# A change to a kernel

A Trainium2 kernel in Tile for eight cores. Each change is traced through the code before it is run; then its result is given, and at the end why.

## The inputs

From the reference program:

~~~python
kernel_name = 'mk_sandwich_d2_jaxref_r8_bbb123'
~~~

The reference program's inputs, by name, type and shape, before any split over the cores:

~~~text
L0_attn_x: bfloat16 [8, 512, 128]
L0_attn_wq: bfloat16 [128, 128]
L0_attn_bq: bfloat16 [128]
L0_attn_wk: bfloat16 [128, 128]
L0_attn_bk: bfloat16 [128]
L0_attn_wv: bfloat16 [128, 128]
L0_attn_bv: bfloat16 [128]
L0_attn_wo: bfloat16 [128, 128]
L0_attn_bo: bfloat16 [128]
L0_ffn_W_fc: bfloat16 [512, 128]
L0_ffn_ln_w: bfloat16 [512]
L0_ffn_ln_b: bfloat16 [512]
L0_ffn_W_proj: bfloat16 [128, 512]
L1_attn_Wq: bfloat16 [16, 128, 64]
L1_attn_Wk: bfloat16 [16, 128, 64]
L1_attn_Wv: bfloat16 [16, 128, 64]
L1_attn_Wo: bfloat16 [1024, 128]
L1_attn_gamma: bfloat16 [128]
L1_attn_beta: bfloat16 [128]
L1_ffn_Wq: bfloat16 [128, 128]
L1_ffn_bq: bfloat16 [128]
L1_ffn_Wk: bfloat16 [128, 128]
L1_ffn_bk: bfloat16 [128]
L1_ffn_Wv: bfloat16 [128, 128]
L1_ffn_bv: bfloat16 [128]
L1_ffn_Wo: bfloat16 [128, 128]
L1_ffn_bo: bfloat16 [128]
L1_ffn_router_w: bfloat16 [128, 1]
L1_ffn_router_b: bfloat16 [1]
L1_ffn_W1: bfloat16 [4, 128, 512]
L1_ffn_b1: bfloat16 [4, 512]
L1_ffn_W2: bfloat16 [4, 512, 128]
L1_ffn_b2: bfloat16 [4, 128]
L1_ffn_ln1_g: bfloat16 [128]
L1_ffn_ln1_b: bfloat16 [128]
L1_ffn_ln2_g: bfloat16 [128]
L1_ffn_ln2_b: bfloat16 [128]
~~~

## The kernel

This version passes the check below. Parts that the changes do not touch are left out, as marked.

~~~python
from concourse import mybir
import concourse.bass as bass
dt = mybir.dt
A = mybir.AluOpType
F = mybir.ActivationFunctionType
ET = mybir.EngineType
X = mybir.AxisListType.X
BF = dt.bfloat16
FP = dt.float32
NT = 4
SC8 = 8.0 ** -0.5
SC64 = 0.125
# ... lines 13 to 15 left out
LAT = {"A": (80, 152, 180, 174), "V": (152, 127, 155, 155), "P": (89, 75, 100, 250), "E": (197, 196, 200, 30)}
# ... lines 17 to 22 left out
def V(d, n=False):
    return ("op", "V", d, n, None)
def PL(d, n=False):
    return ("op", "P", d, n, None)
def PE(d, n=False, w=1.0):
    return ("op", "E", d, n, w)
def AC(d, n=False, tab=None):
    return ("op", "A", d, n, tab)
# ... lines 31 to 36 left out
class Order:
# ... lines 38 to 47 left out
        self.free = {"A": 0.0, "V": 0.0, "P": 0.0, "E": 0.0}
        self.ev = {}
# ... lines 50 to 52 left out
    def add(self, gen, name):
        t = Task(gen, self.prio(name))
        t.name = name
        self.tasks.append(t)
        self.resume(t, None)
# ... lines 58 to 73 left out
    def settle(self, force):
        moved = True
        while moved:
            moved = False
            for t in sorted(self.tasks, key=lambda t: t.prio):
                r = t.req
                while r is not None and t in self.tasks:
                    k = r[0]
                    if k == "wait":
# ... lines 83 to 137 left out
    def run(self):
        while self.tasks:
# ... lines 140 to 177 left out
            done = tuple(fin + x for x in LAT[e])
# ... lines 179 to 181 left out
class Net:
# ... lines 183 to 186 left out
        self.c, self.w, self.s, self.bp, self.pt = pools
        self.banks = banks
        self.k = 0
    def load(self):
        nc, c, ins = self.nc, self.c, self.ins
        W = self.W = {}
        xr = ins["L0_attn_x"].rearrange("b (t p) d -> p (b t) d", p=128)
        self.xin = [c.tile([128, 128], BF, name=f"xin{t}") for t in range(NT)]
        def ld(key, shape, src, eng=None):
# ... lines 196 to 198 left out
        def col(key, name, eng=None):
            ld(key, [128, 1], ins[name].rearrange("(p o) -> p o", o=1), eng)
        def bc(key, name, n):
# ... lines 202 to 204 left out
            ld(key, [128, n], src.rearrange("(o n) -> o n", o=1).broadcast_to([128, n]))
        for t in range(2):
            nc.sync.dma_start(out=self.xin[t][:], in_=xr[:, t, :])
        for k in "kqv":
            ld("w" + k, [128, 128], ins["L0_attn_w" + k][:, :])
        bc("bv", "L0_attn_bv", 128)
        for t in (2, 3):
            nc.sync.dma_start(out=self.xin[t][:], in_=xr[:, t, :])
        self.late_bias = lambda: (col("bk", "L0_attn_bk", nc.gpsimd), col("bq", "L0_attn_bq", nc.gpsimd))
        ld("wfc", [128, 4, 128], ins["L0_ffn_W_fc"].rearrange("(c p) d -> p c d", p=128))
# ... lines 215 to 218 left out
        self.brow, self.bsrc = {}, []
        for key, name, n in (("bo", "L0_attn_bo", 128), ("b2o", "L1_ffn_bo", 128), ("b2", "L1_ffn_b2", 512), ("b1", "L1_ffn_b1", 2048)):
# ... lines 221 to 223 left out
            self.bsrc.append((ro, n, src.rearrange("(o n) -> o n", o=1)))
            self.brow[key] = self.bz[:, ro:ro + n]
            ro += n
        self.ld, self.col, self.bc = ld, col, bc
    def load_late(self):
# ... lines 229 to 232 left out
        for k in "qkv":
            ld("w1" + k, [128, 16, 64], ins["L1_attn_W" + k].rearrange("h d e -> d h e"))
# ... lines 235 to 246 left out
        ld("W1", [128, 4, 512], ins["L1_ffn_W1"].rearrange("e d f -> d e f"))
        ld("W2", [128, 16, 128], ins["L1_ffn_W2"].rearrange("e (c p) d -> p (e c) d", p=128))
    def rows(self):
        for ro, n, src in self.bsrc:
            self.nc.sync.dma_start(out=self.bz[0:1, ro:ro + n], in_=src)
    def alloc_consts(self):
        c = self.c
        self.sts = [c.tile([128, 9], FP, name=f"st{i}") for i in range(20)]
        self.sti = [0, 0]
        self.nhalf = c.tile([128, 1], FP, name="nhalf")
        self.idf = c.tile([128, 128], FP, name="idf")
        self.idb = c.tile([128, 128], BF, name="idb")
        self.hm = c.tile([128, 16, 128], BF, name="hm")
        self.ones = c.tile([128, 128], BF, name="ones")
# ... lines 261 to 266 stand in the diff
        self.rbf = c.tile([128, 1], FP, name="rbf")
        self.warm = c.tile([128, 1], FP, name="warm")
        self.av = [c.tile([128, 16, 9], BF, name=f"ava{t}") for t in range(NT)]
        self.bv = [c.tile([128, 16, 65], BF, name=f"bva{t}") for t in range(NT)]
        self.cv = [c.tile([128, 16, 9], BF, name=f"cva{t}") for t in range(NT)]
    def consts_v(self):
        nc = self.nc
        yield V(60, True)
        nc.vector.memset(self.nhalf[:], -0.5)
        yield ("set", "nh")
        yield V(300)
        nc.vector.memset(self.zer[:], 0.0)
        yield ("set", "zer")
        for i in range(20):
            yield from self.st_init(i)
        yield ("set", "st")
        yield ("set", "st2")
        for t in range(NT):
            yield V(60, True)
            nc.vector.memset(self.av[t][:, :, 8:9], 1.0)
        yield ("set", "av")
        yield V(200, True)
        nc.vector.memset(self.ones[:], 1.0)
        yield ("wait", ["h1"])
        for i in range(2):
            yield AC(950, True)
            nc.scalar.activation(out=self.hm[:, 8 * i:8 * i + 8, :], in_=self.h1[:, 8 * i:8 * i + 8].unsqueeze(2).broadcast_to([128, 8, 128]), func=F.Copy)
        yield ("sync",)
        yield ("set", "hm")
    def st_init(self, i):
        nc, st = self.nc, self.sts[i]
        yield V(60, True)
        nc.vector.memset(st[:, 6:8], 0.0)
        yield V(60, True)
        nc.vector.memset(st[:, 8:9], 128 * (1e-3 if i >= 16 else 1e-5))
    def table(self):
        yield ("wait", ["nh"])
        yield AC(1500)
        self.nc.scalar.activation(out=self.warm[:], in_=self.nhalf[:], func=F.Exp)
    def consts_p(self):
        nc, c = self.nc, self.c
        yield PL(200)
        nc.gpsimd.memset(self.idf[:], 1.0)
        yield PL(200)
        nc.gpsimd.affine_select(out=self.idf[:], in_=self.idf[:], pattern=[[1, 128]], compare_op=A.is_equal,
                                fill=0.0, base=0, channel_multiplier=-1)
        yield PL(180)
        nc.gpsimd.tensor_copy(out=self.idb[:], in_=self.idf[:])
        yield ("set", "id")
        h1 = self.h1 = c.tile([128, 16], FP, name="h1")
        yield PL(1000)
        self.late_bias()
        yield PL(60)
        nc.gpsimd.memset(h1[:], 1.0)
        yield PL(100)
        nc.gpsimd.affine_select(out=h1[:], in_=h1[:], pattern=[[-8, 16]], compare_op=A.is_ge,
                                fill=0.0, base=0, channel_multiplier=1)
        yield PL(100)
        nc.gpsimd.affine_select(out=h1[:], in_=h1[:], pattern=[[8, 16]], compare_op=A.is_ge,
                                fill=0.0, base=7, channel_multiplier=-1)
# ... lines 327 to 330 left out
        nc.gpsimd.affine_select(out=self.mask[:].rearrange("p (h q) -> p h q", h=4), in_=self.mask[:].rearrange("p (h q) -> p h q", h=4),
                                pattern=[[0, 4], [1, 128]], compare_op=A.is_ge, fill=-1e30, base=0, channel_multiplier=-1)
# ... lines 333 to 353 left out
        yield ("wait", ["c0"])
        yield PL(124)
        nc.gpsimd.tensor_copy(out=self.rbf[:], in_=self.W["rb"][:])
    def ffn_weights(self):
        nc, c, W = self.nc, self.c, self.W
        self.q = {}
        yield ("wait", ["id", "fw", "late"])
        for key in ("wfc", "wpj"):
            if key == "wpj":
                yield ("wait", ["a3"])
# ... lines 364 to 385 left out
            bk = yield ("bank", "M")
            pb = bk[:].bitcast(BF)
# ... lines 388 to 409 left out
        ps = yield ("bank", "M")
# ... lines 411 to 413 left out
        for k in range(4):
            nc.tensor.matmul(out=ps[:, 128:256], lhsT=lbb[:, k, :], rhs=self.q["wpj"][:, k, :], start=(k == 0), stop=(k == 3),
                             skip_group_check=True)
# ... lines 417 to 420 left out
    def copy(self, out, src, n, bf=False):
        e = yield ("any", {"V": 65 + n * (0.52 if bf else 1.04), "A": 52 + n / 1.2})
        if e == "V":
            self.nc.vector.tensor_copy(out=out, in_=src)
        else:
            self.nc.scalar.activation(out=out, in_=src, func=F.Copy)
# ... lines 427 to 432 left out
    def stats(self, src, eps, nodep=False):
        nc, s = self.nc, self.s
        if eps == 1e-3:
            st = self.sts[16 + self.sti[1] % 4]
            self.sti[1] += 1
        else:
            st = self.sts[self.sti[0] % 16]
            self.sti[0] += 1
        yield V(202)
        nc.vector.bn_stats(out=st[:, 0:6], in_=src)
        mv = s.tile([128, 2], FP, name="mv")
        yield V(78)
        nc.vector.bn_aggr(out=mv[:], in_=st[:])
        r = yield from self.rstd(mv[:, 1:2], nodep)
        return mv[:, 0:1], r
# ... lines 448 to 452 left out
    def norm(self, out, src, m, r):
        e = yield ("any", {"V": 256, "P": 763})
        (self.nc.vector if e == "V" else self.nc.gpsimd).tensor_scalar(out=out, in0=src, scalar1=m, scalar2=r, op0=A.subtract, op1=A.mult)
# ... lines 456 to 469 left out
    def transpose_b(self, src_bf, name):
        nc = self.nc
        bk = yield ("bank", "M")
        pb = bk[:].bitcast(BF)
# ... lines 474 to 479 left out
    def transpose_f(self, src, name):
        nc = self.nc
        bk = yield ("bank", "M")
# ... lines 483 to 488 left out
    def qkv8(self, xT, pre, t):
        nc, W = self.nc, self.W
# ... lines 491 to 493 left out
        ps = yield ("bank", "M")
# ... lines 495 to 503 left out
        self.qkv[(pre, t)] = (qm, kT, va)
        for i in range(2):
            e = yield ("any", {"V": 602, "P": 2214})
            (nc.vector if e == "V" else nc.gpsimd).tensor_tensor(out=qm[:, 8 * i:8 * i + 8, :], in0=qb[:].unsqueeze(1).broadcast_to([128, 8, 128]),
                                                                 in1=self.hm[:, 8 * i:8 * i + 8, :], op=A.mult)
# ... lines 509 to 513 left out
    def opener(self, key, waits):
        yield ("wait", waits)
        self.o[key] = yield ("bank", "O")
        self.fresh_o.add(key)
        yield ("set", f"open{key}")
    def opened(self, key):
        yield ("wait", [f"open{key}"])
        return self.o[key]
    def begins(self, key):
        if key in self.fresh_o:
            self.fresh_o.remove(key)
            return True
        return False
    def unit8(self, ok, off, q, k, r, diag, waits, vk, done):
        nc = self.nc
        yield ("wait", waits)
        pt = yield ("slot",)
        sp = yield ("bank", "S")
# ... lines 532 to 543 left out
        yield ("wait", [f"{vk}"])
        o = yield from self.opened(ok)
        yield PE(300, w=0.25)
# ... lines 547 to 552 left out
    def finish8(self, o, off, rzo):
        nc = self.nc
        ov = o[:, off:off + 144].rearrange("p (h e) -> p h e", e=9)
        rz = self.rz[:, rzo:rzo + 16]
        yield V(165)
        nc.vector.reciprocal(out=rz.unsqueeze(2), in_=ov[:, :, 8:9])
        at = self.s.tile([128, 128], BF, name="at")
# ... lines 560 to 563 left out
    def project8(self, at, wo, bias, res):
        nc = self.nc
        ps = yield ("bank", "M")
        pb = ps[:].bitcast(BF)
        yield PE(107)
        nc.tensor.transpose(out=pb[:, 512:640], in_=at[:], identity=self.idb[:])
        aT = self.w.tile([128, 128], BF, name="aT" + str(self.nk()))
# ... lines 571 to 580 left out
    def l0_pre(self, t):
        yield ("wait", ["st", f"x{t}"])
# ... lines 583 to 586 left out
        yield ("wait", ["id"])
        xT = yield from self.transpose_b(xn[:], f"xTa{t}")
        yield ("wait", ["hm", "av"])
        yield from self.qkv8(xT, "a", t)
        yield ("set", f"a{t}")
    def l0_post(self, t):
        nc = self.nc
        yield ("wait", [f"A{t}.{j}.{r}" for j in range(t + 1) for r in range(2)])
        o, off = self.o[("a", t // 3)], 144 * (t % 3)
        yield ("wait", ["st2"])
        at = yield from self.finish8(o, off, t * 16)
        yield ("set", f"fa{t}")
        if t >= 2:
            yield ("wait", [f"fa{k}" for k in range(3 * (t // 3), t + 1)])
            yield ("free", "O", o)
        ps = yield from self.project8(at, self.W["wo"], self.brow["bo"], None)
        self.x1[t] = yield from self.resid_ln((self.xin[t][:], None), ps[:, 0:128], f"x1_{t}")
        yield ("free", "M", ps)
        x1 = self.x1[t][0]
        m, r = yield from self.stats(x1, 1e-5)
        xn = self.s.tile([128, 128], BF, name="xnb")
        yield from self.norm(xn[:], x1, m, r)
        self.fT[t] = yield from self.transpose_b(xn[:], f"fT{t}")
        yield ("set", f"gp{t}")
    def l0_gelu(self, ts):
        nc = self.nc
        yield ("wait", [f"gp{t}" for t in ts] + ["wfc"])
        ps = yield ("bank", "S")
        for i, t in enumerate(ts):
            yield PE(428, True)
            for k in range(4):
                nc.tensor.matmul(out=ps[:, i * 512 + k * 128:i * 512 + (k + 1) * 128], lhsT=self.q["wfc"][:, k, :], rhs=self.fT[t][:], start=True, stop=True)
# ... lines 619 to 621 left out
        yield AC(52 + n * 427, False, "G")
        nc.scalar.activation(out=g[:].rearrange("p n a b -> p (n a b)"), in_=ps[:, 0:n * 512], func=F.Gelu)
        yield ("free", "S", ps)
        for i, t in enumerate(ts):
            self.g[t] = g[:, i]
            yield ("set", f"g{t}")
    def l0_ffn(self, t):
        nc, s = self.nc, self.s
        yield ("wait", [f"g{t}", "ffw"])
        g = self.g[t]
        ps = yield ("bank", "M")
        yield PE(430, True)
        for k in range(4):
            nc.tensor.matmul(out=ps[:, 0:129], lhsT=g[:, k, :], rhs=self.wps[:, k, :], start=(k == 0), stop=(k == 3))
        g2 = self.bp.tile([128, 4, 128], BF, name="g2")
        yield V(330)
        nc.vector.tensor_tensor(out=g2[:], in0=g, in1=g, op=A.mult)
        nm = s.tile([128, 1], FP, name="nm")
        yield V(70, True)
        nc.vector.tensor_scalar(out=nm[:], in0=ps[:, 128:129], scalar1=-1.0 / 512, scalar2=None, op0=A.mult)
        yield PE(110)
        for k in range(4):
            nc.tensor.matmul(out=ps[:, 129:130], lhsT=g2[:, k, :], rhs=self.ones[:, 0:1], start=False, stop=(k == 3), skip_group_check=True)
        e2 = s.tile([128, 1], FP, name="e2")
        yield V(70)
        nc.vector.tensor_scalar(out=e2[:], in0=ps[:, 129:130], scalar1=1.0 / 512, scalar2=1e-5, op0=A.mult, op1=A.add)
        var = s.tile([128, 1], FP, name="var")
        yield V(130)
        nc.vector.scalar_tensor_tensor(out=var[:], in0=nm[:], scalar=nm[:, 0:1], in1=e2[:], op0=A.mult, op1=A.subtract, reverse1=True)
        t1 = s.tile([128, 128], FP, name="t1")
        yield V(263, True)
        nc.vector.scalar_tensor_tensor(out=t1[:], in0=self.u, scalar=nm[:, 0:1], in1=ps[:, 0:128], op0=A.mult, op1=A.add)
        r = yield from self.rstd(var[:])
        yield ("sync",)
        yield ("free", "M", ps)
        y = s.tile([128, 128], FP, name="y")
        yield V(263)
        nc.vector.scalar_tensor_tensor(out=y[:], in0=t1[:], scalar=r, in1=self.bb, op0=A.mult, op1=A.add)
        self.x2[t] = yield from self.resid_ln(self.x1[t], y[:], f"x2_{t}")
        W = self.W
        m, r = yield from self.stats(self.x2[t][0], 1e-5)
        xn = self.w.tile([128, 128], FP, name=f"xn3_{t}")
        yield from self.norm(xn[:], self.x2[t][0], m, r)
        self.xn3[t] = xn
# ... lines 666 to 748 stand in the diff
                sch.add(self.safe64(t, hq, done[hq][0]), done[hq][0])
# ... lines 750 to 758 stand in the diff
        sch.add(self.l1_post(t), f"l1_post{t}")
    def l1_norm(self, t, hq, waits):
        nc = self.nc
        yield ("wait", waits)
        o = self.o[("b", t, hq)]
        at = self.at1[t]
        ov = o[:, 0:260].rearrange("p (h e) -> p h e", e=65)
        rzo = 64 + t * 16 + hq * 4
        rz = self.rz[:, rzo:rzo + 4]
        yield V(100)
        nc.vector.reciprocal(out=rz.unsqueeze(2), in_=ov[:, :, 64:65])
        yield V(335)
        nc.vector.tensor_tensor(out=at[:, hq * 4:hq * 4 + 4, :], in0=ov[:, :, 0:64],
                                in1=rz.unsqueeze(2).broadcast_to([128, 4, 64]), op=A.mult)
        yield ("free", "O", o)
        yield ("set", f"N{t}.{hq}")
    def l1_post(self, t):
        nc, s, W = self.nc, self.s, self.W
        av = self.at1[t][:].rearrange("p h e -> p (h e)")
        ps = aT = None
        for hf in range(2):
            yield ("wait", [f"N{t}.{2 * hf}", f"N{t}.{2 * hf + 1}"])
            bk = yield ("bank", "M")
            pb = bk[:].bitcast(BF)
# ... lines 783 to 789 stand in the diff
                ps = yield ("bank", "M")
                yield PE(427)
                nc.tensor.matmul(out=ps[:, 0:128], lhsT=self.idf[:], rhs=self.xn3[t][:], start=True, stop=False)
            yield PE(428)
            for k in range(4):
                nc.tensor.matmul(out=ps[:, 0:128], lhsT=aT[:, k * 128:(k + 1) * 128], rhs=W["w1o"][:, hf * 4 + k, :], start=False, stop=(hf == 1 and k == 3))
        y = ps[:, 0:128]
        z = yield from self.affine(y, 1e-3, W["gam"][:], W["bet"][:], "z")
        yield ("free", "M", ps)
        self.x3[t] = yield from self.resid_ln(self.x2[t], z[:], f"x3_{t}")
        m, r = yield from self.stats(self.x3[t][0], 1e-5)
        xn = self.w.tile([128, 128], FP, name=f"xn4_{t}")
        yield from self.norm(xn[:], self.x3[t][0], m, r)
        u3 = self.w.tile([128, 128], FP, name=f"u3_{t}")
        yield PL(430, True)
        nc.gpsimd.tensor_scalar(out=u3[:], in0=self.x3[t][0], scalar1=self.x3[t][1], scalar2=None, op0=A.subtract)
        self.u3[t] = u3
        self.xn4[t] = xn
        xT = yield from self.transpose_f(xn[:], f"xT4{t}")
        yield from self.qkv8(xT, "c", t)
        yield ("set", f"c{t}")
    def affine(self, y, eps, g, b, name):
        nc, s = self.nc, self.s
        m, r = yield from self.stats(y, eps, True)
        t1 = s.tile([128, 128], FP, name="t1")
        yield V(263)
        nc.vector.scalar_tensor_tensor(out=t1[:], in0=y, scalar=m, in1=g, op0=A.subtract, op1=A.mult)
# ... lines 817 to 819 left out
        nc.vector.scalar_tensor_tensor(out=z[:], in0=t1[:], scalar=r, in1=b, op0=A.mult, op1=A.add)
        return z
    def l2_post(self, t):
        nc, s, W = self.nc, self.s, self.W
        yield ("wait", [f"C{t}.{j}.{r}" for j in range(4) for r in range(2)])
        o, off = self.o[("c", t // 3)], 144 * (t % 3)
        at = yield from self.finish8(o, off, 128 + t * 16)
        yield ("set", f"rz{t}")
        ps = yield from self.project8(at, W["w2o"], self.brow["b2o"], self.xn4[t][:])
        xp = yield from self.affine(ps[:, 0:128], 1e-5, W["ln1_g"][:], W["ln1_b"][:], "xp")
        yield ("free", "M", ps)
        xT = yield from self.transpose_f(xp[:], f"xT5{t}")
        self.xT5[t] = xT
        self.xp[t] = xp
# ... lines 834 to 848 stand in the diff
            nc.scalar.activation(out=hv, in_=sp[:, 0:512], func=F.Relu)
        else:
            nc.vector.tensor_scalar(out=hv, in0=sp[:, 0:512], scalar1=0.0, scalar2=None, op0=A.max)
        yield ("free", "X", sp)
        yield ("set", f"h{t}.{e}")
    def l2_fin(self, t, res):
        nc, s, W = self.nc, self.s, self.W
        yield ("wait", [f"h{t}.{e}" for e in range(4)])
        ps = yield ("bank", "M")
        yield PE(2140)
        nc.tensor.matmul(out=ps[:], lhsT=self.e0[:], rhs=self.brow["b2"], start=True, stop=False, skip_group_check=True)
        for ec in range(16):
            e = ec // 4
            nc.tensor.matmul(out=ps[:, e * 128:(e + 1) * 128], lhsT=self.h[(t, e)][:, ec % 4, :], rhs=W["W2"][:, ec, :], start=False, stop=(ec % 4 == 3), skip_group_check=True)
        yield ("wait", [f"oh{t}"])
        oh = self.oh[t]
        acc = self.xp[t]
        for e in range(4):
            nx = s.tile([128, 128], FP, name="acc")
            yield V(263)
            nc.vector.scalar_tensor_tensor(out=nx[:], in0=ps[:, e * 128:(e + 1) * 128], scalar=oh[:, e:e + 1], in1=acc[:], op0=A.mult, op1=A.add)
# ... lines 870 to 886 stand in the diff
                                       scalar=self.rbf[:, 0:1], accum_out=key[:])
        ki = s.tile([128, 1], dt.int32, name="ki")
        gt = s.tile([128, 1], FP, name="gt")
        fl = s.tile([128, 1], dt.int32, name="fl")
        ef = s.tile([128, 1], FP, name="ef")
        for i in range(5):
            e = (yield ("any", {"V": 69, "P": 90})) if i == 4 else (yield V(69))
            eng = nc.gpsimd if e == "P" else nc.vector
            if i == 0:
                eng.tensor_copy(out=ki[:], in_=key[:])
            elif i == 1:
                eng.tensor_tensor(out=gt[:], in0=ki[:], in1=key[:], op=A.is_gt)
            elif i == 2:
                eng.tensor_tensor(out=fl[:], in0=ki[:], in1=gt[:], op=A.subtract)
            elif i == 3:
                eng.tensor_scalar(out=fl[:], in0=fl[:], scalar1=3, scalar2=None, op0=A.bitwise_and)
            else:
                eng.tensor_copy(out=ef[:], in_=fl[:])
        oh = s.tile([128, 4], FP, name="oh")
        yield V(131)
        nc.vector.tensor_scalar(out=oh[:], in0=self.io4[:], scalar1=ef[:, 0:1], scalar2=None, op0=A.is_equal)
        self.oh[t] = oh
        yield ("set", f"oh{t}")
# ... lines 910 to 916 stand in the diff
        nc, s = self.nc, self.s
        yield ("wait", [f"rz{t}" for t in range(NT)])
        mx = s.tile([128, 1], FP, name="gmx")
        yield V(270)
        nc.vector.tensor_reduce(out=mx[:], in_=self.rz[:], axis=X, op=A.max)
        mn = s.tile([128, 1], FP, name="gmn")
        yield V(270)
        nc.vector.tensor_reduce(out=mn[:], in_=self.rz[:], axis=X, op=A.min)
        b1 = s.tile([128, 1], FP, name="gb1")
        yield V(69)
        nc.vector.tensor_scalar(out=b1[:], in0=mx[:], scalar1=Z_HI, scalar2=None, op0=A.is_gt)
        b2 = s.tile([128, 1], FP, name="gb2")
# ... lines 929 to 932 left out
        nc.vector.tensor_tensor(out=bad[:], in0=b1[:], in1=b2[:], op=A.add)
        ps = yield ("bank", "M")
        yield PE(60)
        nc.tensor.matmul(out=ps[0:1, 0:1], lhsT=bad[:], rhs=self.onef[:, 0:1], start=True, stop=True)
        yield V(69)
        nc.vector.tensor_scalar(out=res[0:1, 128:129], in0=ps[0:1, 0:1], scalar1=1.0, scalar2=None, op0=A.min)
        yield ("free", "M", ps)
    def safe_head(self, key, o, col, w, lhsT, rhs, va, diag, scale):
        nc, s = self.nc, self.s
        n = len(rhs)
        slot = yield ("slot",)
        sp = yield ("bank", "S")
        pt = slot[:].rearrange("p a b -> p (a b)")
        yield PE(107 * n)
        for j in range(n):
            nc.tensor.matmul(out=sp[:, j * 128:j * 128 + 128], lhsT=lhsT, rhs=rhs[j], start=True, stop=True)
        sf = self.bp.tile([128, 512], FP, name="sf")
        yield V(600)
        nc.vector.tensor_copy(out=sf[:, 0:n * 128], in_=sp[:, 0:n * 128])
        if diag:
            yield PL(300)
            nc.gpsimd.affine_select(out=sf[:, n * 128 - 128:n * 128], in_=sf[:, n * 128 - 128:n * 128], pattern=[[-1, 128]],
                                    compare_op=A.is_ge, fill=-3e38, base=0, channel_multiplier=1)
        mx = s.tile([128, 1], FP, name="smx")
        yield V(600)
        nc.vector.tensor_reduce(out=mx[:], in_=sf[:, 0:n * 128], axis=X, op=A.max)
        nb = s.tile([128, 1], FP, name="snb")
        yield V(69)
        nc.vector.tensor_scalar(out=nb[:], in0=mx[:], scalar1=-scale, scalar2=None, op0=A.mult)
        yield AC(478, False, "E")
        nc.scalar.activation(out=pt[:, 0:n * 128], in_=sf[:, 0:n * 128], func=F.Exp, scale=scale, bias=nb[:, 0:1])
        pb = sp[:].bitcast(BF)
        yield PE(107 * n)
        for j in range(n):
            nc.tensor.transpose(out=pb[:, 1024 + j * 128:1152 + j * 128], in_=pt[:, j * 128:j * 128 + 128], identity=self.idb[:])
        yield V(300)
        nc.vector.tensor_copy(out=pt[:, 512:512 + n * 128], in_=pb[:, 1024:1024 + n * 128])
        yield ("free", "S", sp)
        yield PE(60 * n)
        for j in range(n):
            nc.tensor.matmul(out=o[:, col:col + w], lhsT=pt[:, 512 + j * 128:640 + j * 128], rhs=va[j], start=self.begins(key), stop=False, skip_group_check=True)
        yield ("unslot", slot)
    def safe8(self, p, t, n, diag):
        yield ("wait", [f"{p}{j}" for j in range(n)])
        o = yield from self.opened((p, t // 3))
        for h in range(16):
            yield from self.safe_head((p, t // 3), o, 144 * (t % 3) + h * 9, 9, self.qkv[(p, t)][0][:, h, :], [self.qkv[(p, j)][1][:] for j in range(n)],
                                      [self.qkv[(p, j)][2][:, h, :] for j in range(n)], diag, SC8)
        for j in range(n):
# ... lines 982 to 994 stand in the diff
        yield PL(100)
        ship()
    def run(self, res, ship=None):
        safe = ship is None
        self.fresh()
# ... lines 1000 to 1006 stand in the diff
            for t in range(NT):
                sch.ev[f"x{t}"] = (2200.0 + 150 * t,) * 4
            sch.ev["fw"] = (7000.0,) * 4
# ... lines 1010 to 1020 stand in the diff
            for g in range(2):
                sch.add(self.opener((k, g), [f"{k}{3 * g}"]), f"o{k}{g}")
        for t in range(NT):
            if safe:
                sch.add(self.safe8("a", t, t + 1, True), f"SA{t}")
            else:
                for j in range(t + 1):
                    for r in range(2):
                        sch.add(self.unit8(("a", t // 3), 144 * (t % 3), ("a", t), ("a", j), r, j == t, [f"qa{t}.{r}", f"qa{j}.0"], f"a{j}", f"A{t}.{j}.{r}"), f"A{t}.{j}.{r}")
            sch.add(self.l0_post(t), f"l0_post{t}")
        sch.add(self.l0_gelu((0, 1)), "gelu0")
# ... lines 1032 to 1040 stand in the diff
                sch.add(self.safe8("c", t, NT, False), f"SC{t}")
            else:
                for j in range(NT):
                    for r in range(2):
                        sch.add(self.unit8(("c", t // 3), 144 * (t % 3), ("c", t), ("c", j), r, False, [f"qc{t}.{r}", f"qc{j}.0"], f"c{j}", f"C{t}.{j}.{r}"), f"C{t}.{j}.{r}")
            sch.add(self.l2_post(t), f"l2_post{t}")
            sch.add(self.router(t), f"router{t}")
            for e in range(4):
                sch.add(self.moe(t, e), f"moe{t}.{e}")
            sch.add(self.l2_fin(t, res), f"l2_fin{t}")
        sch.run()
def priority(name):
    if name in PRIO:
        return PRIO[name]
# ... lines 1055 to 1088 stand in the diff
    with (
        tc.sbuf_pool(name="c", bufs=1) as c,
        tc.sbuf_pool(name="w", bufs=1) as w,
        tc.sbuf_pool(name="s", bufs=8) as s,
        tc.sbuf_pool(name="bp", bufs=2) as bp,
        tc.psum_pool(name="pp", bufs=1) as pp,
    ):
        banks = ([pp.tile([128, 1024], FP, name=f"big{i}") for i in range(2)], [pp.tile([128, 512], FP, name=f"small{i}") for i in range(4)])
        pt = [c.tile([128, 8, 128], BF, name=f"pt{i}") for i in range(10)]
        net = Net(tc, ins, (c, w, s, bp, pt), banks)
        res = (c.tile([128, 3, 128], BF, name="res0"), c.tile([128, 132], BF, name="res1"))
        every = (c.tile([128, 8, 384], BF, name="every0"), c.tile([128, 8, 132], BF, name="every1"))
        nc.vector.memset(res[1][:, 128:132], 0.0)
        ov = out.rearrange("b (t p) d -> p b t d", p=128)
        def send(cc, k):
            src = res[0][:].rearrange("p t d -> p (t d)") if k == 0 else res[1][:]
            cc.remote_dma_broadcast_einops(every[k][:], src, remote_sem=cc.sems[k], repeat="R p f -> S p R f")
            cc.wait_inc(cc.sems[k], 16, acquire=[every[k][:]])
# ... lines 1107 to 1116 left out
        group = dict(replica_groups=[list(range(8))], shared_outs=[every[0][:], every[1][:]], sems=2)
        with tc.collective(**group) as cc:
            def early():
                send(cc, 0)
                store(0)
            with tc.manual_schedule(engines={ET.PE, ET.Activation, ET.DVE, ET.Pool}):
                net.run(res, early)
            send(cc, 1)
        store(1)
        flag = c.tile([1, 1], dt.int32, name="flag")
        nc.vector.tensor_reduce(out=flag[:], in_=every[1][0:1, :, 128], axis=X, op=A.max)
        bad = nc.values_load(flag[0:1, 0:1], min_val=0, max_val=1)
        with tc.If(bad):
            net.run(res)
            with tc.collective(**group) as cc:
                send(cc, 0)
                send(cc, 1)
            store(0)
            store(1)
~~~

## The check

Each version is built for the chip and then run in the instruction-level simulator with its race detector on. The run must end, and the outputs must be finite and agree with the reference within bounds. A version can fail by a data race, a semaphore race, a deadlock, NaN or inf, wrong values, a read of memory that it has not written, or a refusal by the build. The simulator fills memory that was never written with NaN and refuses most reads of bytes that still belong to an earlier tile. Tile gives a tile its slot at its first write; tiles of one tag take their slots in the order in which the code first writes them, while other ready work may be reordered; a deadlock over slots is found when the kernel is built.

## Change 1, to the kernel above

~~~diff
--- before.py
+++ after.py
@@ -261,6 +261,7 @@
         self.onef = c.tile([128, 128], FP, name="onef")
         self.zer = c.tile([128, 512], BF, name="zer")
         self.mask = c.tile([128, 512], BF, name="mask")
+        self.wqk = [c.tile([128, 4, 128], BF, name=f"wqk{g}") for g in range(4)]
         self.e0 = c.tile([128, 128], BF, name="e0")
         self.io4 = c.tile([128, 4], FP, name="io4")
         self.rz = c.tile([128, 192], FP, name="rz")
@@ -666,83 +667,99 @@
         xT = yield from self.transpose_f(xn[:], f"xT3{t}")
         self.xT3[t] = xT
         yield ("set", f"xT3{t}")
-    def l1_proj(self, t, k, hf):
-        nc = self.nc
-        o = self.b[t]["qkv".index(k)]
-        yield ("wait", [f"xT3{t}"])
-        xT = self.xT3[t]
-        wv = self.W["w1" + k][:].rearrange("p h e -> p (h e)")
+    def l1_weights(self):
+        nc = self.nc
+        yield ("wait", ["id", "late", "lw"])
+        wt = []
+        for k in "qk":
+            slot = yield ("slot",)
+            wt.append(slot)
+            wv = self.W["w1" + k][:].rearrange("p h e -> p (h e)")
+            for hf in range(2):
+                bk = yield ("bank", "X")
+                pb = bk[:].bitcast(BF)
+                yield PE(428)
+                for i in range(4):
+                    cc = hf * 4 + i
+                    nc.tensor.transpose(out=pb[:, i * 128:(i + 1) * 128], in_=wv[:, cc * 128:(cc + 1) * 128], identity=self.idb[:])
+                yield from self.copy(slot[:, hf * 4:hf * 4 + 4, :].rearrange("p a b -> p (a b)"), pb[:, 0:512], 512, True)
+                yield ("free", "X", bk)
+        for g in range(4):
+            ps = yield ("bank", "X")
+            yield PE(428 + 500)
+            for i in range(4):
+                cc, r0 = g * 2 + i // 2, 64 * (i % 2)
+                nc.tensor.matmul(out=ps[:, i * 128:(i + 1) * 128], lhsT=wt[0][r0:r0 + 64, cc, :], rhs=wt[1][r0:r0 + 64, cc, :], start=True, stop=True)
+            yield from self.copy(self.wqk[g][:].rearrange("p a b -> p (a b)"), ps[:, 0:512], 512)
+            yield ("free", "X", ps)
+            yield ("set", f"wqk{g}")
+        for slot in wt:
+            yield ("unslot", slot)
+    def l1_q(self, t, g):
+        nc = self.nc
+        yield ("wait", [f"xT3{t}", f"wqk{g}"])
         ps = yield ("bank", "X")
         yield PE(428)
-        if k == "v":
-            nc.tensor.matmul(out=ps[:, 0:512], lhsT=xT[:], rhs=wv[:, hf * 512:(hf + 1) * 512], start=True, stop=True)
-            yield from self.copy(o[:, hf * 8:hf * 8 + 8, 0:64], ps[:, 0:512].rearrange("p (h e) -> p h e", e=64), 512)
-        else:
-            for cc in range(4):
-                nc.tensor.matmul(out=ps[:, cc * 128:(cc + 1) * 128], lhsT=wv[:, (hf * 4 + cc) * 128:(hf * 4 + cc + 1) * 128], rhs=xT[:], start=True, stop=True)
-            yield from self.copy(o[:, hf * 4:hf * 4 + 4, :].rearrange("p a b -> p (a b)"), ps[:, 0:512], 512)
+        for i in range(4):
+            nc.tensor.matmul(out=ps[:, i * 128:(i + 1) * 128], lhsT=self.wqk[g][:, i, :], rhs=self.xT3[t][:], start=True, stop=True)
+        yield from self.copy(self.bq[t][g][:].rearrange("p a b -> p (a b)"), ps[:, 0:512], 512)
         yield ("free", "X", ps)
-        yield ("set", f"b{k}{t}.{hf}")
-    def unit64(self, t, entries, name, waits):
+        yield ("set", f"bq{t}.{g}")
+    def l1_v(self, t, hf):
+        nc = self.nc
+        yield ("wait", [f"xT3{t}"])
+        wv = self.W["w1v"][:].rearrange("p h e -> p (h e)")
+        ps = yield ("bank", "X")
+        yield PE(428)
+        nc.tensor.matmul(out=ps[:, 0:512], lhsT=self.xT3[t][:], rhs=wv[:, hf * 512:(hf + 1) * 512], start=True, stop=True)
+        yield from self.copy(self.bv[t][:, hf * 8:hf * 8 + 8, 0:64], ps[:, 0:512].rearrange("p (h e) -> p h e", e=64), 512)
+        yield ("free", "X", ps)
+        yield ("set", f"bv{t}.{hf}")
+    def unit64(self, t, blocks, name, waits):
         nc = self.nc
         yield ("wait", waits)
-        slot = yield ("slot",)
+        pt = yield ("slot",)
         sp = yield ("bank", "S")
-        qT = self.b[t][0]
-        n = len(entries)
-        d = [i for i, (j, cc) in enumerate(entries) if j == t]
+        d = [i for i, (j, g) in enumerate(blocks) if j == t]
         pe = bool(d) and t == 3
-        yield PE(214 * n + 350 + (214 * len(d) if pe else 0))
-        if d:
-            assert d == list(range(d[0], d[-1] + 1))
-        if pe:
-            for sd in range(2):
-                nc.tensor.matmul(out=sp[:, sd * 512 + d[0] * 128:sd * 512 + d[-1] * 128 + 128], lhsT=self.idb[:],
-                                 rhs=self.mask[:, 0:128 * len(d)], start=True, stop=False, skip_group_check=True)
-        for i, (j, cc) in sorted(enumerate(entries), key=lambda e: e[1][0] != t):
-            for sd in range(2):
-                nc.tensor.matmul(out=sp[:, sd * 512 + i * 128:sd * 512 + (i + 1) * 128], lhsT=self.b[j][1][64 * sd:64 * sd + 64, cc, :],
-                                 rhs=qT[64 * sd:64 * sd + 64, cc, :], start=j != t or not pe, stop=True, skip_group_check=True)
-        pt = slot[:].rearrange("p (a b) c -> p a b c", a=2)
-        yield AC(52 + n * 213, False, "E")
-        nc.scalar.activation(out=pt[:, :, 0:n, :].rearrange("p a b c -> p a (b c)"),
-                             in_=sp[:].rearrange("p (a b) -> p a b", a=2)[:, :, 0:n * 128], func=F.Exp, scale=SC64)
+        yield PE(854 + (427 * len(d) if pe else 0))
+        for i, (j, g) in enumerate(blocks):
+            if j == t and pe:
+                nc.tensor.matmul(out=sp[:, i * 512:i * 512 + 512], lhsT=self.idb[:], rhs=self.mask[:], start=True, stop=False, skip_group_check=True)
+            nc.tensor.matmul(out=sp[:, i * 512:i * 512 + 512], lhsT=self.xT3[j][:], rhs=self.bq[t][g][:].rearrange("p a b -> p (a b)"),
+                             start=j != t or not pe, stop=True, skip_group_check=True)
+        yield AC(904, False, "E")
+        nc.scalar.activation(out=pt[:].rearrange("p a b -> p (a b)"), in_=sp[:], func=F.Exp, scale=SC64)
         yield ("free", "S", sp)
         if d and not pe:
-            dg = pt[:, :, d[0]:d[-1] + 1, :]
-            yield PL(30 + 258 * len(d))
-            nc.gpsimd.affine_select(out=dg, in_=dg, pattern=[[0, 2], [0, len(d)], [1, 128]], compare_op=A.is_ge,
+            dg = pt[:, d[0] * 4:d[-1] * 4 + 4, :]
+            yield PL(30 + 515 * len(d))
+            nc.gpsimd.affine_select(out=dg, in_=dg, pattern=[[0, 4 * len(d)], [1, 128]], compare_op=A.is_ge,
                                     fill=0.0, base=0, channel_multiplier=-1)
-        hqs = sorted({cc // 2 for j, cc in entries})
-        yield ("wait", [f"bv{j}.{hq // 2}" for j in sorted({j for j, cc in entries}) for hq in hqs])
-        os = {}
-        for hq in hqs:
-            os[hq] = yield from self.opened(("b", t, hq))
-        yield PE(108 * n + 60)
-        for i, (j, cc) in enumerate(entries):
-            o = os[cc // 2]
-            for sd in range(2):
-                hl = (cc % 2) * 2 + sd
-                nc.tensor.matmul(out=o[:, hl * 65:hl * 65 + 65], lhsT=pt[:, sd, i, :], rhs=self.b[j][2][:, cc * 2 + sd, :],
-                                 start=self.begins(("b", t, cc // 2)), stop=False, skip_group_check=True)
-        yield ("unslot", slot)
+        yield ("wait", sorted({f"bv{j}.{g // 2}" for j, g in blocks}))
+        for g in sorted({g for j, g in blocks}):
+            yield from self.opened(("b", t, g))
+        yield PE(108 * 4 + 60)
+        for i, (j, g) in enumerate(blocks):
+            o = self.o[("b", t, g)]
+            for hl in range(4):
+                nc.tensor.matmul(out=o[:, hl * 65:hl * 65 + 65], lhsT=pt[:, i * 4 + hl, :], rhs=self.bv[j][:, g * 4 + hl, :],
+                                 start=self.begins(("b", t, g)), stop=False, skip_group_check=True)
+        yield ("unslot", pt)
         yield ("set", name)
     def plan64(self, t):
         out = []
         for P in range(2):
-            ccs = range(P * 4, P * 4 + 4)
-            if t == 0:
-                us = [[(0, cc) for cc in ccs]]
-            elif t == 2:
-                us = [[(j, cc) for j in (0, 1) for cc in ccs[0:2]], [(j, cc) for j in (0, 1) for cc in ccs[2:4]], [(2, cc) for cc in ccs]]
-            else:
-                us = [[(j, cc) for j in (j0, j0 + 1) for cc in ccs[h:h + 2]] for h in (0, 2) for j0 in range(0, t + 1, 2)]
+            gs = (2 * P, 2 * P + 1)
+            us = [[(j, g), (j + 1, g)] for g in gs for j in range(0, t, 2)]
+            if t % 2 == 0:
+                us.append([(t, g) for g in gs])
             out.append(us)
         return out
     def l1_tasks(self, sch, t, safe):
         done = [[], [], [], []]
         for hq in range(4):
-            sch.add(self.opener(("b", t, hq), [f"bq{t}.{hq // 2}"]), f"ob{t}.{hq}")
+            sch.add(self.opener(("b", t, hq), [f"bq{t}.{hq}"]), f"ob{t}.{hq}")
         if safe:
             for hq in range(4):
                 done[hq].append(f"SB{t}.{hq}")
@@ -750,9 +767,9 @@
         for P, us in enumerate([] if safe else self.plan64(t)):
             for ui, ent in enumerate(us):
                 nm = f"B{t}.{P}.{ui}"
-                for hq in {cc // 2 for j, cc in ent}:
-                    done[hq].append(nm)
-                sch.add(self.unit64(t, ent, nm, [f"bk{j}.{P}" for j in sorted({j for j, cc in ent})] + [f"bq{t}.{P}"]), nm)
+                for g in {g for j, g in ent}:
+                    done[g].append(nm)
+                sch.add(self.unit64(t, ent, nm, [f"xT3{j}" for j in sorted({j for j, g in ent})] + [f"bq{t}.{g}" for g in sorted({g for j, g in ent})]), nm)
         self.at1[t] = self.w.tile([128, 16, 64], BF, name=f"at1_{t}")
         for hq in range(4):
             sch.add(self.l1_norm(t, hq, done[hq]), f"N{t}.{hq}")
@@ -783,7 +800,7 @@
             yield PE(428)
             for k in range(4):
                 nc.tensor.transpose(out=pb[:, k * 128:(k + 1) * 128], in_=av[:, (hf * 4 + k) * 128:(hf * 4 + k + 1) * 128], identity=self.idb[:])
-            aT = self.w.tile([128, 512], BF, name=f"aT1_{t}_{hf}")
+            aT = self.w.tile([128, 512], BF, name=f"aT1_{t % 2}_{hf}")
             yield from self.copy(aT[:], pb[:, 0:512], 512, True)
             yield ("free", "M", bk)
             if hf == 0:
@@ -834,15 +851,19 @@
         yield ("set", f"xp{t}")
     def moe(self, t, e):
         nc, W = self.nc, self.W
+        yield ("wait", [f"rz{t}"])
+        old = self.bq[t][e]
+        h = self.h[(t, e)] = old[:].rearrange("p a b -> p (a b)")[:, 0:512].rearrange("p (a b) -> p a b", b=128)
         yield ("wait", [f"xp{t}"])
-        old = (self.b[t][0], self.b[t][1], self.at1[t], self.qkv[("c", t)][0])[e]
-        h = self.h[(t, e)] = old[:].rearrange("p a b -> p (a b)")[:, 0:512].rearrange("p (a b) -> p a b", b=128)
+        sp = yield ("bank", "X")
+        yield PE(428)
+        for cc in range(4):
+            nc.tensor.matmul(out=sp[:, cc * 128:(cc + 1) * 128], lhsT=self.brow["b1"][:, (e * 4 + cc) * 128:(e * 4 + cc + 1) * 128], rhs=self.e0[:], start=cc == 0, stop=False, skip_group_check=True)
+        yield ("wait", [f"xp{t}"])
         xT = self.xT5[t]
-        sp = yield ("bank", "X")
-        yield PE(856)
+        yield PE(428)
         for cc in range(4):
-            nc.tensor.matmul(out=sp[:, cc * 128:(cc + 1) * 128], lhsT=self.brow["b1"][:, (e * 4 + cc) * 128:(e * 4 + cc + 1) * 128], rhs=self.e0[:], start=True, stop=False)
-            nc.tensor.matmul(out=sp[:, cc * 128:(cc + 1) * 128], lhsT=W["W1"][:, e, cc * 128:(cc + 1) * 128], rhs=xT[:], start=False, stop=True)
+            nc.tensor.matmul(out=sp[:, cc * 128:(cc + 1) * 128], lhsT=W["W1"][:, e, cc * 128:(cc + 1) * 128], rhs=xT[:], start=False, stop=True, skip_group_check=True)
         hv = h.rearrange("p a b -> p (a b)")
         en = yield ("any", {"V": 597, "A": 478})
         if en == "A":
@@ -870,17 +891,19 @@
             acc = nx
         yield ("free", "M", ps)
         z = yield from self.affine(acc[:], 1e-5, W["ln2_g"][:], W["ln2_b"][:], "z")
-        m, r = yield from self.stats(z[:], 1e-5)
+        m, r = yield from self.stats(z[:], 1e-5, True)
         n = s.tile([128, 128], FP, name="n")
-        yield from self.norm(n[:], z[:], m, r)
-        e = yield ("any", {"V": 202, "P": 409})
-        (nc.vector if e == "V" else nc.gpsimd).tensor_tensor(out=res[0][:, t, :] if t < 3 else res[1][:, 0:128], in0=n[:], in1=self.u3[t][:], op=A.add)
+        yield V(198)
+        nc.vector.tensor_scalar(out=n[:], in0=z[:], scalar1=m, scalar2=None, op0=A.subtract)
+        yield ("sync",)
+        yield V(263)
+        nc.vector.scalar_tensor_tensor(out=res[0][:, t, :] if t < 3 else res[1][:, 0:128], in0=n[:], scalar=r, in1=self.u3[t][:], op0=A.mult, op1=A.add)
         yield ("set", f"out{t}")
     def router(self, t):
         nc, s, W = self.nc, self.s, self.W
         yield ("wait", [f"xp{t}"])
         xp = self.xp[t]
-        kt = s.tile([128, 128], FP, name="kt")
+        kt = self.bp.tile([128, 128], FP, name="kt")
         key = s.tile([128, 1], FP, name="key")
         yield V(280)
         nc.vector.tensor_tensor_reduce(out=kt[:], in0=xp[:], in1=W["rw"][:], op0=A.mult, op1=A.add, scale=1.0,
@@ -910,7 +933,7 @@
     def filler(self, bank):
         self.nc.tensor.matmul(out=bank, lhsT=self.zer[:, 0:128], rhs=self.zer[:], start=True, stop=True)
     def fresh(self):
-        for k in ("fT", "xT3", "x1", "g", "x2", "xn3", "b", "x3", "u3", "xn4", "xT5", "xp", "oh", "at1"):
+        for k in ("fT", "xT3", "x1", "g", "x2", "xn3", "bq", "x3", "u3", "xn4", "xT5", "xp", "oh", "at1"):
             setattr(self, k, [None] * NT)
         self.qkv, self.o, self.h, self.fresh_o = {}, {}, {}, set()
     def guard(self, res):
@@ -982,13 +1005,12 @@
             for r in range(2):
                 yield ("set", f"{p.upper()}{t}.{j}.{r}")
     def safe64(self, t, hq, done):
-        yield ("wait", [f"b{k}{j}.{hq // 2}" for j in range(t + 1) for k in "qkv"])
+        yield ("wait", [f"bq{t}.{hq}"] + [f"xT3{j}" for j in range(t + 1)] + [f"bv{j}.{hq // 2}" for j in range(t + 1)])
         o = yield from self.opened(("b", t, hq))
         for hl in range(4):
             h = hq * 4 + hl
-            cc, r0 = h // 2, 64 * (h % 2)
-            yield from self.safe_head(("b", t, hq), o, hl * 65, 65, self.b[t][0][r0:r0 + 64, cc, :], [self.b[j][1][r0:r0 + 64, cc, :] for j in range(t + 1)],
-                                      [self.b[j][2][:, h, :] for j in range(t + 1)], True, SC64)
+            yield from self.safe_head(("b", t, hq), o, hl * 65, 65, self.bq[t][hq][:, hl, :], [self.xT3[j][:] for j in range(t + 1)],
+                                      [self.bv[j][:, h, :] for j in range(t + 1)], True, SC64)
         yield ("set", done)
     def send_early(self, ship):
         yield ("wait", [f"out{t}" for t in range(3)])
@@ -1000,7 +1022,7 @@
         sch = Order(self.banks, self.pt, {"S": 2, "O": 3, "M": 4, "X": 4}, None if safe else self.filler, priority)
         self.sch = sch
         if safe:
-            for k in ("st", "st2", "id", "hm", "av", "mask", "zer", "late", "wfc", "ffw", "x0", "x1", "x2", "x3"):
+            for k in ("wqk0", "wqk1", "wqk2", "wqk3", "st", "st2", "id", "hm", "av", "mask", "zer", "late", "wfc", "ffw", "x0", "x1", "x2", "x3"):
                 sch.ev[k] = (0.0,) * 4
         else:
             self.alloc_consts()
@@ -1010,11 +1032,13 @@
             sch.add(self.consts_v(), "consts_v")
             sch.add(self.consts_p(), "consts_p")
             sch.add(self.table(), "table")
+            sch.ev["lw"] = (16000.0,) * 4
             sch.add(self.ffn_weights(), "ffn_weights")
+            sch.add(self.l1_weights(), "l1_weights")
             sch.add(self.guard(res[1]), "guard")
             sch.add(self.send_early(ship), "send_early")
         for t in range(NT):
-            self.b[t] = tuple(self.w.tile([128, 8, 128], BF, name=f"b{k}T{t}") for k in "qk") + (self.bv[t],)
+            self.bq[t] = [self.w.tile([128, 4, 128], BF, name=f"bq{t}_{g}") for g in range(4)]
         for t in range(NT):
             sch.add(self.l0_pre(t), f"l0_pre{t}")
         for k in "ac":
@@ -1032,9 +1056,10 @@
         sch.add(self.l0_gelu((2, 3)), "gelu2")
         for t in range(NT):
             sch.add(self.l0_ffn(t), f"l0_ffn{t}")
-            for k in "kqv":
-                for hf in range(2):
-                    sch.add(self.l1_proj(t, k, hf), f"b{k}{t}.{hf}")
+            for g in range(4):
+                sch.add(self.l1_q(t, g), f"bq{t}.{g}")
+            for hf in range(2):
+                sch.add(self.l1_v(t, hf), f"bv{t}.{hf}")
             self.l1_tasks(sch, t, safe)
         for t in range(NT):
             if safe:
@@ -1055,34 +1080,14 @@
     k = name.rstrip("0123456789.")
     n = [int(i) for i in name[len(k):].split(".") if i]
     t = n[0] if n else 0
-    base = {"ffn_weights": 8, "guard": 50, "l0_pre": 1 + t, "A": 10 + t, "SA": 10 + t, "l0_post": 3 + t, "l0_ffn": 3 + t, "bk": 3 + t, "bq": 3 + t,
+    base = {"ffn_weights": 8, "l1_weights": 9, "guard": 50, "l0_pre": 1 + t, "A": 10 + t, "SA": 10 + t, "l0_post": 3 + t, "l0_ffn": 3 + t, "bk": 3 + t, "bq": 3 + t,
             "bv": 3.5 + t, "l1_post": 3 + t, "l2_post": 9 - t, "router": 9.5 - t, "moe": 9.6 - t, "l2_fin": 9.6 - t,
             "B": 20 + 2 * t, "SB": 20 + 2 * t, "N": 19 + 2 * t, "ob": 20 + 2 * t, "oa": 10, "oc": 30, "SC": 30 + t}
     if k == "C":
         t, j = n[0], n[1]
         return 30 + max(t, j) if max(t, j) < 3 else (34 + t if t < 3 else 38)
     return base.get(k, 0)
-PRIO = {
-    "consts_v": 38, "consts_p": 75, "table": 95, "ffn_weights": 85, "guard": 154, "send_early": 175, "l0_pre0": 10, "l0_pre1": 93, "l0_pre2": 152,
-    "l0_pre3": 125, "oa0": 82, "oa1": 65, "oc0": 168, "oc1": 55, "A0.0.0": 92, "A0.0.1": 91, "l0_post0": 177, "A1.0.0": 17, "A1.0.1": 16, "A1.1.0": 4,
-    "A1.1.1": 0, "l0_post1": 119, "A2.0.0": 2, "A2.0.1": 148, "A2.1.0": 46, "A2.1.1": 68, "A2.2.0": 107, "A2.2.1": 109, "l0_post2": 84, "A3.0.0": 44,
-    "A3.0.1": 37, "A3.1.0": 56, "A3.1.1": 9, "A3.2.0": 19, "A3.2.1": 18, "A3.3.0": 144, "A3.3.1": 114, "l0_post3": 47, "gelu0": 147, "gelu2": 53,
-    "l0_ffn0": 35, "bk0.0": 77, "bk0.1": 42, "bq0.0": 165, "bq0.1": 63, "bv0.0": 131, "bv0.1": 124, "ob0.0": 21, "ob0.1": 88, "ob0.2": 90, "ob0.3": 5,
-    "B0.0.0": 1, "B0.1.0": 79, "N0.0": 132, "N0.1": 126, "N0.2": 25, "N0.3": 20, "l1_post0": 130, "l0_ffn1": 181, "bk1.0": 66, "bk1.1": 49, "bq1.0": 71,
-    "bq1.1": 41, "bv1.0": 167, "bv1.1": 139, "ob1.0": 70, "ob1.1": 104, "ob1.2": 59, "ob1.3": 72, "B1.0.0": 106, "B1.0.1": 108, "B1.1.0": 96,
-    "B1.1.1": 162, "N1.0": 98, "N1.1": 134, "N1.2": 99, "N1.3": 7, "l1_post1": 135, "l0_ffn2": 76, "bk2.0": 32, "bk2.1": 180, "bq2.0": 58, "bq2.1": 136,
-    "bv2.0": 74, "bv2.1": 73, "ob2.0": 157, "ob2.1": 43, "ob2.2": 34, "ob2.3": 81, "B2.0.0": 86, "B2.0.1": 62, "B2.0.2": 36, "B2.1.0": 52,
-    "B2.1.1": 113, "B2.1.2": 101, "N2.0": 164, "N2.1": 129, "N2.2": 170, "N2.3": 14, "l1_post2": 146, "l0_ffn3": 87, "bk3.0": 118, "bk3.1": 12,
-    "bq3.0": 155, "bq3.1": 45, "bv3.0": 89, "bv3.1": 94, "ob3.0": 179, "ob3.1": 97, "ob3.2": 161, "ob3.3": 151, "B3.0.0": 143, "B3.0.1": 102,
-    "B3.0.2": 3, "B3.0.3": 8, "B3.1.0": 166, "B3.1.1": 40, "B3.1.2": 128, "B3.1.3": 61, "N3.0": 172, "N3.1": 173, "N3.2": 174, "N3.3": 178,
-    "l1_post3": 137, "C0.0.0": 138, "C0.0.1": 145, "C0.1.0": 30, "C0.1.1": 69, "C0.2.0": 27, "C0.2.1": 103, "C0.3.0": 160, "C0.3.1": 48,
-    "l2_post0": 112, "router0": 67, "moe0.0": 120, "moe0.1": 111, "moe0.2": 121, "moe0.3": 122, "l2_fin0": 100, "C1.0.0": 149, "C1.0.1": 117,
-    "C1.1.0": 50, "C1.1.1": 28, "C1.2.0": 182, "C1.2.1": 80, "C1.3.0": 51, "C1.3.1": 54, "l2_post1": 158, "router1": 11, "moe1.0": 39, "moe1.1": 29,
-    "moe1.2": 127, "moe1.3": 163, "l2_fin1": 24, "C2.0.0": 183, "C2.0.1": 60, "C2.1.0": 22, "C2.1.1": 23, "C2.2.0": 171, "C2.2.1": 153, "C2.3.0": 31,
-    "C2.3.1": 26, "l2_post2": 33, "router2": 116, "moe2.0": 156, "moe2.1": 133, "moe2.2": 110, "moe2.3": 13, "l2_fin2": 169, "C3.0.0": 141,
-    "C3.0.1": 159, "C3.1.0": 105, "C3.1.1": 123, "C3.2.0": 115, "C3.2.1": 150, "C3.3.0": 57, "C3.3.1": 15, "l2_post3": 64, "router3": 142, "moe3.0": 78,
-    "moe3.1": 176, "moe3.2": 83, "moe3.3": 140, "l2_fin3": 6,
-}
+PRIO = {}
 def kernel(tc, ins, outs):
     nc = tc.nc
     out = outs[0]
~~~

### Trace

1. Hunks, in order.
 - `alloc_consts`: adds `wqk`, four [128,4,128] BF tiles of pool `c`.
 - `l1_proj` becomes `l1_weights` (two pt slots, X banks), `l1_q` (X bank, into `bq[t][g]`) and `l1_v`. `unit64` takes two 512-column blocks over `sp`. `plan64` and the openers go by `g`.
 - `l1_tasks`: new waits `xT3{j}`, `bq{t}.{g}`.
 - `l1_post`: tag `aT1_{t % 2}_{hf}`.
 - `moe`: `h` lies over `bq[t][e]`; the X bank is taken and the bias matmuls run before the wait on `xp{t}`; one `start`.
 - `l2_fin`: centre, sync, scale and add. `router`: `kt` moves to `bp`.
 - `fresh`, `safe64`, `run`, `priority`: `bq` for `b`, safe events, `lw`, the new task, `PRIO = {}`.

2. Space. `wqk` adds 4 x 1024 = 4096 B per partition. Four `bq` tiles of 1024 B replace two of 2048 B per `t`. Eight `aT1` tags become four, saving 4096 B. `kt` goes from 8 x 512 to 2 x 512, saving 3072 B. The sum falls by 3072 B.

3. Is the algebra right? The transposes put chunk `cc` (two heads of 64) into the slot as [e, d]. The product with `lhsT=wt[0]` (q) and `rhs=wt[1]` (k) is Wq Wk^T. `l1_q` gives (Wq Wk^T)^T xT = Wk Wq^T xT[q]. `unit64` with `lhsT=self.xT3[j][:]` then gives [k, q] scores. For g=1, i=3: cc = 2+1 = 3, r0 = 64, which is head 7 = 4g+i. Right.

4. Bank use in that product. `ps = yield ("bank", "X")` is used as `ps[:, 0:512]`: 512 FP32 are 2 KiB, one bank. The four matmuls of g=0 are:
 - i=0: cc 0, rows 0 to 63, columns 0:128
 - i=1: cc 0, rows 64 to 127, columns 128:256
 - i=2: cc 1, rows 0 to 63, columns 256:384
 - i=3: cc 1, rows 64 to 127, columns 384:512

 A K=64 operand starting at partition 64 lands in another row tile than one starting at 0. So adjacent instructions on TensorE come from different row tiles and write all four quadrants of one bank.

5. Is anything ordering them? They lie in one `for i in range(4)` with no yield, sync or other engine's work between. The next wait on them is the copy after the loop. The Trainium skill's PSUM page says that different row tiles cannot access the same bank at the same time and that software must order them; two such writes were measured to raise a collision from 4 columns up. Here each writes 128 columns.

6. Does PE issue order close it? The Trainium skill's TensorE page has matmuls start and complete in program order, but matmuls of distinct row groups run concurrently, about 4 ns apart in start. With 128 columns streaming for tens of ns, i=0 and i=1 overlap. Start and end order therefore does not keep the writes apart. Disjoint columns do not help either, because the collision goes by bank and quadrant. Dependency tracking gives two TensorE instructions queue order only, which suffices except across row tiles.

7. Did the removed code do the same? Old `unit64` alternated rows 0 and 64 too, but wrote `sp[:, sd * 512 + i * 128:...]` with `sp` 1024 FP32 wide: side 0 went to one bank, side 1 to the other. Each row tile had its own bank, and that separation is what `l1_weights` lacks. `yield PE(428 + 500)` only states a cost to the order model, perhaps for a stall between row tiles; it is no wait in the printed lines.

8. Matmul flags elsewhere. In `moe`, cc=0 has `start` and clears the bank's bits; cc=1 to 3 find clear bits and overwrite; the second loop adds. In `unit64` with t=3, the mask matmul starts 512 columns and the scores add onto it; `mask` is 4 heads by 128, so the width fits. All of these use 128 rows.

9. `plan64`, by hand. t=0: one unit [(0,0),(0,1)] for P=0. t=1: [(0,g),(1,g)]. t=2: [(0,g),(1,g)] per g, then [(2,0),(2,1)]. t=3: j=0 and j=2 per g. Always two blocks, so the 1024-wide Exp reads only written columns. The select for t=1 covers pt 4:8, for t=2 it covers 0:8; pattern [0,4n],[1,128] matches.

10. Does `h` over `bq[t][e]` overwrite live data? The wait `rz{t}` comes after all C units of `t`, which need `c{j}` for every j, hence every B unit. The later writer therefore follows all readers.

11. `moe` holding an X bank before `xp{t}`: could `l2_post` starve? It asks for M directly after setting `rz{t}`, and its base 9 - t sorts before 9.6 - t in `settle`. After `free` it asks again at once. The allocation lines 83 to 137 are left out, so no finding rests here.

12. Reused `aT1` slots: t=2's tile needs t=0's last read. B2 at base 24 sorts after B0 at 20, and `l1_post0` before `l1_post2`. Nothing printed reverses them.

13. Safe path: `wqk0` to `wqk3` are preset events and the tiles survive from the first run. `safe_head` gets [d, q] and [d, k], giving [q, k]. Each new name has its writer.

14. `l2_fin`: `n` is written before `("sync",)` and read after it; `r` is a per-partition SBUF scalar. `kt` is written and never read. Both hold.

15. Weighing. The algebra, flags, waits and space close. One place does not: the alternating `r0` in `l1_weights` puts two row tiles into one X bank back to back, on every schedule. The forecast is a PSUM bank conflict there, before the first `wqk` copy. The doubt is the 500 in the cost, which hints that a serialisation of row tiles may exist that the printed lines do not show.

Verdict before the run: it fails with a data race (chance of passing: 42 in 100).

### Result

The version failed with a data race.

~~~text
concourse.bass_interp.WorkerRaceCondition: Worker process crashed during simulation: 1 (exit code 1), 2 (exit code 1), 3 (exit code 1), 4 (exit code 1), 5 (exit code 1), 6 (exit code 1), 7 (exit code 1), 8 (exit code 1)
Worker 1 raised bass_rust.PsumBankConflict: PSUM bank conflict (core 0): PE WRITE(small1_112) and the earlier PE WRITE(small1_112) both use PSUM bank 5, partitions 0-31, and nothing orders them: the earlier instruction is PE instruction #516 and engine PE is only synchronized with PE instructions through #466. PSUM collision: two Tensor Engine matmuls from different row tiles (stationary operands at SBUF partitions 0 and 64, tiling mode 64x128) write the same PSUM bank quadrant (partitions 0-127 and 0-127) without ordering. The PE array runs different row tiles of one tiling mode concurrently; [cut]
Prior Instruction I-819 :  PE Matmult wait:S[DVE_88]>=125 out=[dt.float32@small1_112_set:[[512, 128], [1, 128]]] in=[dt.bfloat16@pt9_124_set:[[1024, 64], [1, 128]], dt.bfloat16@pt8_123_set:[[1024, 64], [1, 128]]] start_tensor_calc=True stop_tensor_calc=True tile_size=(64, 128) tile_position=(0, 0) ldweights=False  layer=timed_kernel
Current Instruction I-820 :  PE Matmult out=[dt.float32@small1_112_set+128:[[512, 128], [1, 128]]] in=[dt.bfloat16@pt9_124_set+65536:[[1024, 64], [1, 128]], dt.bfloat16@pt8_123_set+65536:[[1024, 64], [1, 128]]] start_tensor_calc=True stop_tensor_calc=True tile_size=(64, 128) tile_position=(64, 0) ldweights=False  layer=timed_kernel
Prior Instruction Traceback:
File "kernel.py", line 1128, in kernel
net.run(res, early)
File "kernel.py", line 1076, in run
sch.run()
File "kernel.py", line 181, in run
self.resume(t, e)
File "kernel.py", line 60, in resum
~~~

## Trying a fix

Steps 4 to 7 of the trace found it. Instructions I-819 and I-820 are `l1_weights` matmuls i=0 and i=1: `pt` operands at partitions 0 and 64, tile_position (0, 0) and (64, 0), outputs at `small1_112` columns 0 and 128, PSUM bank 5.

~~~diff
--- before.py
+++ after.py
@@ -685,13 +685,18 @@
                 yield from self.copy(slot[:, hf * 4:hf * 4 + 4, :].rearrange("p a b -> p (a b)"), pb[:, 0:512], 512, True)
                 yield ("free", "X", bk)
-        for g in range(4):
-            ps = yield ("bank", "X")
-            yield PE(428 + 500)
-            for i in range(4):
-                cc, r0 = g * 2 + i // 2, 64 * (i % 2)
-                nc.tensor.matmul(out=ps[:, i * 128:(i + 1) * 128], lhsT=wt[0][r0:r0 + 64, cc, :], rhs=wt[1][r0:r0 + 64, cc, :], start=True, stop=True)
-            yield from self.copy(self.wqk[g][:].rearrange("p a b -> p (a b)"), ps[:, 0:512], 512)
-            yield ("free", "X", ps)
-            yield ("set", f"wqk{g}")
+        for g0 in (0, 2):
+            for sd in range(2):
+                r0 = 64 * sd
+                ps = yield ("bank", "X")
+                yield PE(428 + 500)
+                for i in range(4):
+                    cc = g0 * 2 + i
+                    nc.tensor.matmul(out=ps[:, i * 128:(i + 1) * 128], lhsT=wt[0][r0:r0 + 64, cc, :], rhs=wt[1][r0:r0 + 64, cc, :], start=True, stop=True)
+                for k in range(2):
+                    yield from self.copy(self.wqk[g0 + k][:].rearrange("p (a s) b -> p a s b", s=2)[:, :, sd, :],
+                                         ps[:, k * 256:(k + 1) * 256].rearrange("p (a b) -> p a b", b=128), 256)
+                yield ("free", "X", ps)
+            yield ("set", f"wqk{g0}")
+            yield ("set", f"wqk{g0 + 1}")
         for slot in wt:
             yield ("unslot", slot)
~~~

Each X bank now receives four matmuls of one row tile, and a reuse of the bank waits for its copies, hence for those matmuls. Chunk cc and side `sd` reach head 2cc+sd, as before. There are still four bank takes and no more space; the copies rise from four to eight and shift the order. A later fault that the conflict hid, in `moe` or in the tolerance of the bf16 product, remains the main risk. Chance of passing: 76 in 100.

The patched version passed the check.

The run confirms that one row tile to each X bank ends the conflict, and that the strided copies build a `wqk` whose results stay within bounds; nothing was run on a chip. This is a cure: only the two row tiles are parted. What it gives up is the early `wqk0` and `wqk2`: each is now announced with its neighbour, after the second bank. No other printed place of the failing version reads 64-row operands.

## Why change 1 failed

The rule comes from the Trainium skill's PSUM page: different row tiles may not write one bank at the same time, and software must order them. Queue order does not do so, and disjoint columns do not help. Before the change the operands alternated in the same way, but each side had its own bank of `sp`.

A chip would meet this fault too: the page measured error 1004 for such pairs from 4 FP32 columns up, and these write 128.

The trace in hindsight. The forecast was right, and by the real cause. Steps 4 to 6 decided it, and step 7's contrast with the removed `unit64` holds.

Step 2 recounts: +4096 - 4096 - 3072 = -3072 B. Steps 1 and 11 are false on `moe`: the diff keeps `yield ("wait", [f"xp{t}"])` as a context line ahead of `sp = yield ("bank", "X")`, so the X bank and the bias matmuls come after `xp{t}`, and the second wait on it adds nothing. The starvation that step 11 asks about therefore cannot arise, and the verdict did not rest on it.

Step 11 left `settle` open because its lines are left out, and step 12's reuse order leaned on the priorities. The result settles the doubt in steps 7 and 15: the extra 500 of PE cost stands for no ordering. The patched version keeps that 500 and passes because the row tiles no longer share a bank.

To carry over. When K=64 matmuls read operands at partitions 0 and 64, check that two row tiles of one tiling mode never write one PSUM bank and quadrant without a wait or an explicit drain between them; disjoint columns and PE program order do not separate them.
